# A change to a kernel

A Trainium2 kernel in Tile for eight cores. Each change is traced through the code before it is run; then its result is given, and at the end why.

## The inputs

From the reference program:

~~~python
kernel_name = 'mk_seq_preln_d1_jaxref_r2_aa6592'
_drawn_inputs = setup_float32
def setup_float32(seed: int=0):
    np.random.seed(seed)
    _w = jnp.asarray
    def _L0_attn_setup():
        import jax, jax.numpy as jnp
        import numpy as np
        BATCH, SEQ, D_MODEL = (4, 1024, 512)
        D_STATE, D_CONV = (16, 4)
        def _silu(u):
            return u * jax.nn.sigmoid(u)
        key = jax.random.key(0)
        ks = jax.random.split(key, 6)
        s = 0.02
        x = jax.random.normal(ks[0], (BATCH, SEQ, D_MODEL), jnp.float32)
        in_proj_w = jax.random.normal(ks[1], (2 * D_MODEL, D_MODEL), jnp.float32) * s
        conv_w = jax.random.normal(ks[2], (D_MODEL, D_CONV), jnp.float32) * s
        conv_b = jax.random.normal(ks[3], (D_MODEL,), jnp.float32) * s
        x_proj_w = jax.random.normal(ks[4], (2 * D_STATE + 1, D_MODEL), jnp.float32) * s
        A_log = jnp.log(jnp.broadcast_to(jnp.arange(1, D_STATE + 1, dtype=jnp.float32), (D_MODEL, D_STATE)))
        D_param = jnp.ones((D_MODEL,), jnp.float32)
        out_proj_w = jax.random.normal(ks[5], (D_MODEL, D_MODEL), jnp.float32) * s
        return {'x': x, 'in_proj_w': in_proj_w, 'conv_w': conv_w, 'conv_b': conv_b, 'x_proj_w': x_proj_w, 'A_log': A_log, 'D_param': D_param, 'out_proj_w': out_proj_w}
    _L0_attn_in = _L0_attn_setup()
    def _L0_ffn_setup():
        import jax, jax.numpy as jnp
        import numpy as np
        TOP_K = 2
        EPS = 1e-10
        key = jax.random.key(0)
        k1, k2, k3, k4 = jax.random.split(key, 4)
        B, S, H, E = (4, 1024, 512, 8)
        tokens = jax.random.normal(k1, (B, S, H), dtype=jnp.float32)
        router_w = jax.random.normal(k2, (E, H), dtype=jnp.float32) * (1.0 / np.sqrt(H))
        router_b = jax.random.normal(k3, (E,), dtype=jnp.float32) * 0.01
        expert_weights = jax.random.normal(k4, (E, H, H), dtype=jnp.float32) * (1.0 / np.sqrt(H))
        return {'tokens': tokens, 'router_w': router_w, 'router_b': router_b, 'expert_weights': expert_weights}
    _L0_ffn_in = _L0_ffn_setup()
    _d = {'L0_attn_x': _L0_attn_in['x'], 'L0_attn_in_proj_w': _L0_attn_in['in_proj_w'], 'L0_attn_conv_w': _L0_attn_in['conv_w'], 'L0_attn_conv_b': _L0_attn_in['conv_b'], 'L0_attn_x_proj_w': _L0_attn_in['x_proj_w'], 'L0_attn_A_log': _L0_attn_in['A_log'], 'L0_attn_D_param': _L0_attn_in['D_param'], 'L0_attn_out_proj_w': _L0_attn_in['out_proj_w'], 'L0_ffn_router_w': _L0_ffn_in['router_w'], 'L0_ffn_router_b': _L0_ffn_in['router_b'], 'L0_ffn_expert_weights': _L0_ffn_in['expert_weights']}
    _x0 = _d['L0_attn_x']
    _d['L0_attn_x'] = jax.random.normal(jax.random.fold_in(jax.random.key(0), 1), (8, 1024, 512), dtype=_x0.dtype)
    del _x0
    return _d
def setup_float32(seed=0):
    import zlib
    import numpy as np
    out = dict(_drawn_inputs(seed))
    spreads = {'L0_attn_D_param': (1.0, 0.6)}
    factors = {'L0_attn_in_proj_w': 2.886,
     'L0_attn_conv_w': 3.533,
     'L0_attn_conv_b': 3.38,
     'L0_attn_x_proj_w': 8.0,
     'L0_attn_A_log': 8.0,
     'L0_attn_out_proj_w': 2.727}
    for name, (base, spread) in spreads.items():
        noise = np.random.default_rng([zlib.crc32(name.encode()), seed]).standard_normal(out[name].shape)
        drawn = base * np.exp(spread * noise) if base else spread * noise
        out[name] = jnp.asarray(drawn.astype(out[name].dtype))
    for name, factor in factors.items():
        out[name] = (out[name] * factor).astype(out[name].dtype)
    return out
def setup_inputs():
    return {k: jnp.asarray(v).astype(jnp.bfloat16) for k, v in setup_float32(0).items()}
~~~

## The kernel

This version passes the check below.

~~~python
from contextlib import ExitStack
from concourse import mybir, bass
import concourse.tile as tile
from concourse.libnrt import PhysicalAddress, logical_to_physical_core_id, get_dma_mask_from_physical
BF = mybir.dt.bfloat16
F32 = mybir.dt.float32
U32 = mybir.dt.uint32
ALU = mybir.AluOpType
AF = mybir.ActivationFunctionType
ET = mybir.EngineType
L, D, NS, NE, DT = 1024, 512, 16, 8, 4
CHUNKS = [384, 384, 256]
PIECES = [3, 3, 1, 1]
LA, LAG, NDBD, NH, STAG = 9, 8, 32, 6, 12
LM = max(CHUNKS)
LN_EPS = 1e-5
EPS = 1e-10
def input_shard_spec():
    return {"L0_attn_x": (("core_a", "core_b", "hbm"), None, None)}
def route(arm, r_src, r_dst):
    base = arm.logical - arm.logical % 8
    s = logical_to_physical_core_id(base + r_src, arm.node_id_4)
    d = logical_to_physical_core_id(base + r_dst, arm.node_id_4)
    pa = PhysicalAddress.from_phys(d, node_id=arm.node_id_4)
    return pa, get_dma_mask_from_physical(s, d)
class Streams:
    def __init__(self):
        self.items = []
    def add(self, gen, delay=1):
        self.items.append([gen, delay])
    def tick(self):
        for it in list(self.items):
            it[1] -= 1
            if it[1] <= 0:
                try:
                    it[1] = next(it[0]) or 1
                except StopIteration:
                    self.items.remove(it)
    def drain(self, n=2000):
        while self.items:
            self.tick()
            n -= 1
            assert n, "streams stuck"
class Banks:
    def __init__(self, pool):
        self.pool, self.tags, self.live = pool, ["mm"], 0
    def free(self):
        return self.live < 2 * len(self.tags)
    def take(self, shape, dtype=F32):
        self.live += 1
        tag = self.tags[0]
        self.tags = self.tags[1:] + [tag]
        return self.pool.tile(shape, dtype, name=tag, tag=tag, bufs=2)
    def drop(self):
        self.live -= 1
def kernel(tc, ins, outs):
    nc = tc.nc
    V, A, P, T, S = nc.vector, nc.scalar, nc.gpsimd, nc.tensor, nc.sync
    x_in = ins["L0_attn_x"]
    out = outs[0]
    NCH = len(CHUNKS)
    NL = L // 128
    starts = [sum(CHUNKS[:i]) for i in range(NCH)]
    with (
        tc.sbuf_pool(name="const", bufs=1) as cp,
        tc.sbuf_pool(name="work", bufs=1) as wp,
        tc.psum_pool(name="psum", bufs=1) as pp,
        tc.tile_pool(name="dram", bufs=1, space=bass.MemoryType.DRAM) as dp,
    ):
        def w_tile(shape, dtype, name, bufs):
            return wp.tile(shape, dtype, name=name, tag=name, bufs=bufs)
        resp = [cp.tile([128, n, D], BF, name=f"x{i}") for i, n in enumerate(PIECES)]
        xt = res = [resp[i][:, j] for i, n in enumerate(PIECES) for j in range(n)]
        win = cp.tile([128, DT, 2 * D], BF, name="win")
        cw = cp.tile([128, DT, 4], BF, name="cw")
        cb = cp.tile([128, DT], BF, name="cb")
        alog = cp.tile([128, DT, NS], BF, name="alog")
        dpar = cp.tile([128, DT], BF, name="dpar")
        wxr = cp.tile([33, D], BF, name="wxr")
        wo = cp.tile([128, DT, D], BF, name="wo")
        rwr = cp.tile([NE, D], BF, name="rwr")
        rb = cp.tile([1, NE], BF, name="rb")
        wexp = cp.tile([128, NE, DT, D], BF, name="wexp")
        ident = cp.tile([128, 128], BF, name="ident")
        identf = cp.tile([128, 128], F32, name="identf")
        ones = cp.tile([128, 128], BF, name="ones")
        epst = cp.tile([128, 1], F32, name="epst")
        iota = cp.tile([128, 2, NE], F32, name="iota")
        carry = cp.tile([128, DT, NS], BF, name="carry")
        cbf = cp.tile([128, DT], F32, name="cbf")
        nega = cp.tile([128, DT, NS], F32, name="nega")
        cdiag = cp.tile([128, DT, 4, 128], BF, name="cdiag")
        ddiag = cp.tile([128, DT, 128], BF, name="ddiag")
        wx = cp.tile([128, DT, 33], BF, name="wx")
        rw = cp.tile([128, DT, NE], BF, name="rw")
        mhi = cp.tile([128, DT, NE], BF, name="mhi")
        mlo = cp.tile([128, DT, NE], BF, name="mlo")
        srep = cp.tile([128, NE], F32, name="srep")
        rbrep = cp.tile([128, NE], F32, name="rbrep")
        xrh = cp.tile([128, NL, NE], BF, name="xrh")
        xrl = cp.tile([128, NL, NE], BF, name="xrl")
        xs = cp.tile([128, DT, 4 + LM], BF, name="xs")
        banks = Banks(pp)
        bg = Streams()
        st = [dict() for _ in CHUNKS]
        live = {}
        x2live, kpos, moeq = [0], [0], [0]
        def load_x(t):
            S.dma_start(out=xt[t], in_=x_in[0, t * 128:(t + 1) * 128, :])
        def early_loads():
            for t in range(CHUNKS[0] // 128):
                load_x(t)
            S.dma_start_transpose(win[:, :, 0:D], ins["L0_attn_in_proj_w"][0:D, :])
            S.dma_start(out=wxr[:], in_=ins["L0_attn_x_proj_w"][:, :])
            S.dma_start(out=cw[:], in_=ins["L0_attn_conv_w"].rearrange("(t p) k -> p t k", p=128))
            with nc.allow_non_contiguous_dma(reason="small per-channel vectors"):
                S.dma_start(out=cb[:], in_=ins["L0_attn_conv_b"].rearrange("(t p) -> p t", p=128))
                S.dma_start(out=dpar[:], in_=ins["L0_attn_D_param"].rearrange("(t p) -> p t", p=128))
            S.dma_start(out=alog[:], in_=ins["L0_attn_A_log"].rearrange("(t p) n -> p t n", p=128))
            S.dma_start_transpose(win[:, :, D:2 * D], ins["L0_attn_in_proj_w"][D:2 * D, :])
            for t in range(CHUNKS[0] // 128, NL):
                load_x(t)
        lt = {}
        def late_loads():
            S.dma_start_transpose(wo[:], ins["L0_attn_out_proj_w"][:, :])
            lt["won"] = w_tile([128, DT, D], BF, "xe", 3)
            S.dma_start(out=lt["won"][:], in_=ins["L0_attn_out_proj_w"].rearrange("(t p) d -> p t d", p=128))
            S.dma_start(out=rwr[:], in_=ins["L0_ffn_router_w"][:, :])
            S.dma_start(out=rb[:], in_=ins["L0_ffn_router_b"].rearrange("(o e) -> o e", o=1))
            for h in range(2):
                lt["xT", h] = w_tile([128, DT, L // 2], BF, "xe", 3)
                S.dma_start_transpose(lt["xT", h][:], x_in[0, h * (L // 2):(h + 1) * (L // 2), :])
            for e in range(NE):
                S.dma_start(out=wexp[:, e], in_=ins["L0_ffn_expert_weights"][e].rearrange("(t p) d -> p t d", p=128))
        def early_consts():
            A.preload_act_table_set("natural_log_exp_and_others")
            P.memset(ident[:], 0.0)
            P.affine_select(out=ident[:], in_=ident[:], compare_op=ALU.not_equal, fill=1.0, base=0,
                            pattern=[[-1, 128]], channel_multiplier=1)
            P.memset(epst[:], LN_EPS)
            P.memset(ones[:], 1.0)
            P.memset(xs[:, :, 0:4], 0.0)
            for e in range(NE):
                P.memset(iota[:, :, e:e + 1], float(e))
            P.tensor_copy(identf[:], ident[:])
        def diag_consts():
            for dt in range(DT):
                P.affine_select(out=cdiag[:, dt], in_=cw[:, dt].unsqueeze(2).to_broadcast([128, 4, 128]),
                                compare_op=ALU.is_equal, fill=0.0, base=0, pattern=[[0, 4], [-1, 128]], channel_multiplier=1)
            P.affine_select(out=ddiag[:], in_=dpar[:].unsqueeze(2).to_broadcast([128, DT, 128]),
                            compare_op=ALU.is_equal, fill=0.0, base=0, pattern=[[0, DT], [-1, 128]], channel_multiplier=1)
        spare = []
        def spin(n):
            for _ in range(0 if x2live[0] > CHUNKS[-1] // 128 else n):
                T.matmul(spare[-1], ident[:], ident[:], start=True, stop=True)
        def need_bank():
            while not banks.free():
                yield 1
        def setup_router():
            yield from need_bank()
            ps = banks.take([128, DT, NE], BF)
            for dt in range(DT):
                T.transpose(ps[:, dt], rwr[:, dt * 128:(dt + 1) * 128], ident[0:NE, 0:NE])
            yield 1
            A.copy(rw[:], ps[:])
            banks.drop()
            yield 2
            yield from need_bank()
            ps = banks.take([128, DT + 2, NE])
            for dt in range(DT):
                for ot in range(DT):
                    T.matmul(ps[:, dt], lt["won"][:, ot, dt * 128:(dt + 1) * 128], rw[:, ot], start=ot == 0, stop=ot == DT - 1)
            for dt in range(DT):
                T.matmul(ps[:, DT], ones[:], rw[:, dt], start=dt == 0, stop=dt == DT - 1)
            T.matmul(ps[:, DT + 1], ones[0:1, :], rb[:], start=True, stop=True)
            yield 2
            A.copy(mhi[:], ps[:, 0:DT])
            A.copy(srep[:], ps[:, DT])
            A.copy(rbrep[:], ps[:, DT + 1])
            yield 1
            V.tensor_tensor(mlo[:], ps[:, 0:DT], mhi[:], ALU.subtract)
            banks.drop()
            yield 1
            yield from need_bank()
            ps = banks.take([128, NL, NE])
            for t in range(NL):
                h, o = divmod(t, NL // 2)
                for dt in range(DT):
                    T.matmul(ps[:, t], lt["xT", h][:, dt, o * 128:(o + 1) * 128], rw[:, dt], start=dt == 0, stop=dt == DT - 1)
                if t % 2:
                    yield 1
            yield 1
            A.copy(xrh[:], ps[:])
            yield 2
            V.tensor_tensor(xrl[:], ps[:], xrh[:], ALU.subtract)
            banks.drop()
        def head(c):
            first = c == 0
            Lc, l0 = CHUNKS[c], starts[c]
            NT = Lc // 128
            s = st[c]
            mv = w_tile([128, NT, 2], F32, "mv", 2)
            r = w_tile([128, NT], F32, "rstd", 2)
            for t in range(NT):
                bs = w_tile([128, 6], F32, "bs", 4)
                V.bn_stats(bs[:], xt[l0 // 128 + t])
                V.bn_aggr(mv[:, t], bs[:])
                yield 1
            yield 1
            while live.get("hold"):
                yield 1
            A.activation(r[:], mv[:, :, 1], AF.Ln, bias=epst[:])
            A.activation(r[:], r[:], AF.Exp, scale=-0.5)
            if first:
                A.preload_act_table_set("silu_and_others")
            yield 1
            xnT = w_tile([128, DT, Lc], BF, "xnT", 1)
            tps, xns = {}, {}
            for t in range(NT + 2):
                if t < NT:
                    xns[t] = w_tile([128, D], BF, "xn", 3)
                    V.tensor_scalar(xns[t][:], xt[l0 // 128 + t], mv[:, t, 0:1], r[:, t:t + 1], ALU.subtract, ALU.mult)
                if 1 <= t <= NT:
                    yield from need_bank()
                    if first:
                        spin(8)
                    tps[t - 1] = banks.take([128, DT, 128], BF)
                    for dt in range(DT):
                        T.transpose(tps[t - 1][:, dt], xns[t - 1][:, dt * 128:(dt + 1) * 128], ident[:])
                if t >= 2:
                    (V.tensor_copy if first and t % 2 else A.copy)(xnT[:, :, (t - 2) * 128:(t - 1) * 128], tps[t - 2][:])
                    banks.drop()
                yield 1
            if first:
                V.tensor_copy(cbf[:], cb[:])
                ps = banks.take([128, DT, 64], BF)
                for dt in range(DT):
                    T.transpose(ps[:, dt, 0:33], wxr[:, dt * 128:(dt + 1) * 128], ident[0:33, 0:33])
                V.tensor_copy(wx[:], ps[:, :, 0:33])
                banks.drop()
            else:
                Lp = CHUNKS[c - 1]
                V.tensor_copy(xs[:, :, 0:4], xs[:, :, Lp:Lp + 4])
            pend = None
            def evac():
                et, ps = pend
                (V.tensor_copy if first and et % 2 else A.copy)(xs[:, et, 4:4 + Lc], ps[:])
                banks.drop()
            def proj(off):
                yield from need_bank()
                ps = banks.take([128, Lc])
                for dt in range(DT):
                    T.matmul(ps[:], win[:, dt, off:off + 128], xnT[:, dt], start=dt == 0, stop=dt == DT - 1)
                    if dt == 1 and not first:
                        yield 1
                return ps
            for et in range(DT):
                ps = yield from proj(et * 128)
                if pend:
                    evac()
                pend = (et, ps)
                yield 1
            evac()
            yield 1
            xc = s["xc"] = w_tile([128, DT, Lc], BF, "xc", 3)
            zs = s["zs"] = w_tile([128, DT, Lc], BF, "zs", 3)
            def conv(et):
                yield from need_bank()
                ps = banks.take([128, Lc])
                for k in range(4):
                    T.matmul(ps[:], cdiag[:, et, k], xs[:, et, 1 + k:1 + k + Lc], start=k == 0, stop=k == 3)
                A.activation(xc[:, et], ps[:], AF.Silu, bias=cbf[:, et:et + 1])
                banks.drop()
            def zproj(et):
                yield from need_bank()
                ps = banks.take([128, Lc])
                for dt in range(DT):
                    T.matmul(ps[:], win[:, dt, D + et * 128:D + (et + 1) * 128], xnT[:, dt], start=dt == 0, stop=dt == DT - 1)
                A.activation(zs[:, et], ps[:], AF.Silu)
                banks.drop()
            def silus(fs):
                while live.get("hold"):
                    yield 1
                live["hold"] = True
                A.preload_act_table_set("silu_and_others")
                for f in fs:
                    for et in range(DT):
                        yield from f(et)
                        yield 1
                A.preload_act_table_set("natural_log_exp_and_others")
                live["hold"] = False
            if first:
                for et in range(DT):
                    yield from conv(et)
                A.preload_act_table_set("natural_log_exp_and_others")
                s["zgate"] = lambda: silus([zproj])
            else:
                yield from silus([conv, zproj])
            yield 1
            yield from need_bank()
            pr = banks.take([128, NT, 33])
            for t in range(NT):
                for dt in range(DT):
                    T.matmul(pr[:, t], xc[:, dt, t * 128:(t + 1) * 128], wx[:, dt], start=dt == 0, stop=dt == DT - 1)
            yield 1
            sq, sa = w_tile([128, NT, 1], F32, "sq", 2), w_tile([128, NT, 1], F32, "sa", 2)
            A.activation(sa[:], pr[:, :, 32:33], AF.Abs)
            A.activation(sa[:], sa[:], AF.Exp, scale=-1.0)
            A.activation(sa[:], sa[:], AF.Ln, bias=1.0)
            yield 2
            yield from need_bank()
            pc = banks.take([NS, Lc])
            for dt in range(DT):
                T.matmul(pc[:], wx[:, dt, NS:2 * NS], xc[:, dt], start=dt == 0, stop=dt == DT - 1)
            yield 1
            V.scalar_tensor_tensor(sq[:], pr[:, :, 32:33], 0.0, sa[:], ALU.max, ALU.add)
            dB = s["dB"] = w_tile([128, NS, NT], BF, "dB", 3)
            V.tensor_tensor(dB[:].rearrange("p n t -> p t n"), pr[:, :, 0:NS], sq[:].to_broadcast([128, NT, NS]), ALU.mult)
            banks.drop()
            ct = w_tile([NS, Lc], BF, "ct", 1)
            A.copy(ct[:], pc[:])
            banks.drop()
            cd = dp.tile([NS, Lc], BF, name=f"cd{c}")
            S.dma_start(out=cd[:], in_=ct[:])
            s["cd"], s["crep"] = cd, []
            bg.add(dbd_stream(c))
            bg.add(crep_stream(c))
            if first:
                bg.tick()
            yield 1
            yield from need_bank()
            dr = banks.take([128, Lc])
            for t in range(NT):
                T.matmul(dr[:, t * 128:(t + 1) * 128], sq[:, t].to_broadcast([128, 128]), identf[:], start=True, stop=True)
            xcT = s["xcT"] = w_tile([128, NT, D], BF, "xcT", 3)
            s["yg"] = w_tile([128, DT, Lc], BF, "yg", 2)
            def xtr(t):
                ps = banks.take([128, DT, 128], BF)
                for dt in range(DT):
                    T.transpose(ps[:, dt], xc[:, dt, t * 128:(t + 1) * 128], ident[:])
                return ps
            def xcp(t, ps):
                (V.tensor_copy if first else A.copy)(xcT[:, t], ps[:].rearrange("p a b -> p (a b)"))
                banks.drop()
            if first:
                A.activation(nega[:], alog[:], AF.Exp)
                V.tensor_scalar(nega[:], nega[:], -1.0, None, ALU.mult)
            yield 1
            o = 0 if first else 1
            dl = s["dl"] = w_tile([128, o + Lc], F32, "dl", 3)
            if o:
                A.mul(dl[:, 0:1], epst[:], 0.0)
            A.copy(dl[:, o:o + Lc], dr[:])
            banks.drop()
            yield 1
            for t in range(NT):
                yield from need_bank()
                ps = xtr(t)
                yield 1
                xcp(t, ps)
            s["ready"] = True
        def crep_stream(c):
            s = st[c]
            for n in range(0, NS, 2):
                while c and live.get("crepfree", 0) <= (c - 1) * 8 + n // 2 - 2:
                    yield 1
                cr = w_tile([128, 2, CHUNKS[c]], BF, "crep", 10)
                for j in range(2):
                    S.dma_start(out=cr[:, j], in_=s["cd"][n + j:n + j + 1, :].to_broadcast([128, CHUNKS[c]]))
                s["crep"].append(cr)
                if c:
                    yield 1
            if c == 0:
                late_loads()
        def dbd_stream(c):
            s = st[c]
            s["dbd"] = {}
            NT = CHUNKS[c] // 128
            for n in range(NS):
                while c * NS + n - NDBD >= live.get("dbdfree", 0):
                    yield 1
                db = w_tile([128, NT, 128], BF, "dbd", NDBD)
                P.affine_select(out=db[:], in_=s["dB"][:, n, :].unsqueeze(2).to_broadcast([128, NT, 128]),
                                compare_op=ALU.is_equal, fill=0.0, base=0,
                                pattern=[[0, NT], [-1, 128]], channel_multiplier=1)
                s["dbd"][n] = db
                if n >= 5 or c:
                    left = 64 * c - kpos[0] - 6
                    yield max(1, min(4, left // (NS - n))) if c else 1
        KEYS = [(c, dt, n) for c in range(NCH) for dt in range(DT) for n in range(NS)]
        NK = len(KEYS)
        def bgen(k):
            if k >= NK:
                return
            c, dt, n = KEYS[k]
            s, Lc = st[c], CHUNKS[c]
            while n not in s["dbd"]:
                bg.tick()
            b = live["b", k] = pp.tile([128, 512], F32, name="b", tag="b", bufs=2)
            o = 1 if c else 0
            if c:
                T.matmul(b[:, 0:1], ident[:], carry[:, dt, n:n + 1], start=True, stop=True)
            for t in range(Lc // 128):
                T.matmul(b[:, o + t * 128:o + (t + 1) * 128], s["xcT"][:, t, dt * 128:(dt + 1) * 128], s["dbd"][n][:, t], start=True, stop=True)
            if c == 0 and not banks.live:
                spare[0] = b[:, 384:512]
                spin(1)
            if dt == DT - 1:
                live["dbdfree"] = c * NS + n + 1
        daq = []
        def da_flush():
            for _ in range(2):
                if daq and not live.get("hold"):
                    da(daq.pop(0))
        def da(k):
            if k >= NK:
                return
            c, dt, n = KEYS[k]
            W = CHUNKS[c] + (c > 0)
            dA = live["dA", k] = w_tile([128, W], F32, "dA", LA + 2)
            A.activation(dA[:], st[c]["dl"][:, 0:W], AF.Exp, scale=nega[:, dt, n:n + 1])
        def scan(k):
            c, dt, n = KEYS[k]
            Lc = CHUNKS[c]
            if n % 2 == 0:
                live["h", k // 2] = live["hs", k // 2] = w_tile([128, 2, Lc + (c > 0)], BF, "h", NH)
            h = live["h", k // 2]
            W = Lc + (c > 0)
            V.tensor_tensor_scan(h[:, n % 2], live.pop(("dA", k))[:], live.pop(("b", k))[:, 0:W], 0.0, ALU.mult, ALU.add)
        def save(k):
            c, dt, n = KEYS[k]
            if n % 2 and c < NCH - 1:
                A.copy(carry[:, dt, n - 1:n + 1], live["hs", k // 2][:, :, CHUNKS[c] - (c == 0)])
            live.pop(("hs", k // 2), None)
        def hmul(k):
            c, dt, n = KEYS[k]
            hc = live["hc", k // 2] = w_tile([128, 2, CHUNKS[c]], BF, "hc", NH)
            E = V if k == NK - 1 else P
            E.tensor_tensor(hc[:], live.pop(("h", k // 2))[:, :, (c > 0):], st[c]["crep"][n // 2][:], ALU.mult)
            if dt == DT - 1:
                live["crepfree"] = c * 8 + n // 2 + 1
        def ysum(k):
            if not 0 <= k < NK:
                return
            c, dt, n = KEYS[k]
            if n == 0:
                live["y", c, dt] = pp.tile([128, CHUNKS[c]], F32, name="y", tag="y", bufs=2)
                T.matmul(live["y", c, dt][:], ddiag[:, dt], st[c]["xc"][:, dt], start=True, stop=False)
            y = live["y", c, dt]
            T.matmul(y[:], ident[:], live["hc", k // 2][:, n % 2], start=False, stop=n == NS - 1)
            if n == NS - 1:
                live["gate"] = (c, dt)
        def gate():
            if "gate" in live:
                c, dt = live.pop("gate")
                V.tensor_tensor(st[c]["yg"][:, dt], live.pop(("y", c, dt))[:], st[c]["zs"][:, dt], ALU.mult)
                if dt == DT - 1:
                    bg.add(post(c), 2)
        def chain(c, t, tail):
            s = st[c]
            gt = starts[c] // 128 + t
            ts = slice(t * 128, (t + 1) * 128)
            sm = lambda n, name, d=F32: w_tile([128, n], d, name, 3)
            while x2live[0] >= 2 and not tail:
                yield 1
            x2live[0] += 1
            xtag = "y" if tail else "x2"
            x2 = pp.tile([128, D], F32, name=xtag, tag=xtag, bufs=2)
            T.matmul(x2[:], ident[:], xt[gt], start=True, stop=False)
            for dt in range(DT):
                T.matmul(x2[:], s["yg"][:, dt, ts], wo[:, dt], start=False, stop=dt == DT - 1)
            yield 1
            yield from need_bank()
            lg = banks.take([128, NE])
            T.matmul(lg[:], ident[:], xrh[:, gt], start=True, stop=False)
            T.matmul(lg[:], ident[:], xrl[:, gt], start=False, stop=False)
            for dt in range(DT):
                T.matmul(lg[:], s["yg"][:, dt, ts], mhi[:, dt], start=False, stop=False)
                T.matmul(lg[:], s["yg"][:, dt, ts], mlo[:, dt], start=False, stop=dt == DT - 1)
            if tail:
                spin(16)
            yield 2
            bs, mv = w_tile([128, 6], F32, "bs2", 3), sm(2, "mv2")
            V.bn_stats(bs[:], x2[:])
            V.bn_aggr(mv[:], bs[:])
            yield 1
            while live.get("hold"):
                yield 1
            r, nmr, lt1, lgs = sm(1, "r2"), sm(1, "nmr"), sm(NE, "lt1"), sm(NE, "lgs")
            A.activation(r[:], mv[:, 1:2], AF.Ln, bias=epst[:])
            V.scalar_tensor_tensor(lt1[:], srep[:], mv[:, 0:1], lg[:], ALU.mult, ALU.subtract, reverse1=True)
            banks.drop()
            A.activation(r[:], r[:], AF.Exp, scale=-0.5)
            yield 1
            V.scalar_tensor_tensor(nmr[:], mv[:, 0:1], -1.0, r[:], ALU.mult, ALU.mult)
            V.scalar_tensor_tensor(lgs[:], lt1[:], r[:], rbrep[:], ALU.mult, ALU.add)
            yield 1
            xn = w_tile([128, D], BF, "xn2", 2)
            A.activation(xn[:], x2[:], AF.Identity, bias=nmr[:], scale=r[:])
            m8, ix, negm = sm(8, "m8"), sm(8, "ix", U32), sm(1, "negm")
            V.max(m8[:], lgs[:])
            if tail:
                spin(12)
            yield 1
            A.mul(negm[:], m8[:, 0:1], -1.0)
            V.max_index(ix[:], m8[:], lgs[:])
            yield from need_bank()
            tp = banks.take([128, DT, 128], BF)
            for ht in range(DT):
                T.transpose(tp[:, ht], xn[:, ht * 128:(ht + 1) * 128], ident[:])
            while live.get("hold"):
                yield 1
            ex, sz, e2 = sm(NE, "ex"), sm(2, "sz"), sm(2, "e2")
            A.activation(ex[:], lgs[:], AF.Exp, bias=negm[:], accum_out=sz[:, 1:2])
            A.activation(e2[:], m8[:, 0:2], AF.Exp, bias=negm[:], accum_out=sz[:, 0:1])
            mk = w_tile([128, 2, NE], F32, "mk", 3)
            yield 1
            V.tensor_tensor(mk[:], iota[:], ix[:, 0:2].unsqueeze(2).to_broadcast([128, 2, NE]), ALU.is_equal)
            xnT = w_tile([128, DT, 128], BF, "xn2T", 2)
            A.copy(xnT[:], tp[:])
            banks.drop()
            yield 1
            s_, Z = sz[:, 0:1], sz[:, 1:2]
            dm, g, cc, cf = sm(2, "dm"), sm(1, "g"), sm(2, "cc2"), sm(NE, "cf", BF)
            V.scalar_tensor_tensor(dm[:, 0:1], Z, EPS, s_, ALU.mult, ALU.add)
            V.scalar_tensor_tensor(dm[:, 1:2], dm[:, 0:1], EPS, s_, ALU.mult, ALU.max)
            yield 1
            V.reciprocal(dm[:], dm[:])
            if tail:
                spin(12)
            V.tensor_scalar(g[:], dm[:, 0:1], s_, EPS, ALU.mult, ALU.mult)
            V.tensor_scalar(cc[:], e2[:], dm[:, 1:2], None, ALU.mult)
            yield 1
            V.scalar_tensor_tensor(cc[:], cc[:], g[:], cc[:], ALU.mult, ALU.add)
            V.tensor_tensor(mk[:], mk[:], cc[:].unsqueeze(2).to_broadcast([128, 2, NE]), ALU.mult)
            yield 1
            V.tensor_tensor(cf[:], mk[:, 0], mk[:, 1], ALU.add)
            yield 1
            cr = w_tile([128, NE, 128], BF, "cr", 2)
            def crmm(hf):
                ps = banks.take([128, 4, 128])
                for j in range(4):
                    e = hf * 4 + j
                    T.matmul(ps[:, j], cf[:, e:e + 1].to_broadcast([128, 128]), ident[:], start=True, stop=True)
                return ps
            xes = []
            bg.add(moe(c, t, x2, xes, tail), 1)
            for hf in range(2):
                yield from need_bank()
                ps = crmm(hf)
                yield 1
                A.copy(cr[:, hf * 4:(hf + 1) * 4], ps[:])
                banks.drop()
                yield 1
                xe = w_tile([128, 4, DT, 128], BF, "xe", 3)
                V.tensor_tensor(xe[:], xnT[:].unsqueeze(1).to_broadcast([128, 4, DT, 128]),
                                cr[:, hf * 4:(hf + 1) * 4].unsqueeze(2).to_broadcast([128, 4, DT, 128]), ALU.mult)
                xes.append(xe)
        def moe(c, t, x2, xes, tail):
            gt = starts[c] // 128 + t
            step = 4 if tail else 2
            while moeq[0] != gt:
                yield 1
            for i0 in range(0, NE * DT, step):
                while i0 // (4 * DT) >= len(xes):
                    yield 1
                for i in range(i0, i0 + step):
                    e, ht = divmod(i, DT)
                    T.matmul(x2[:], xes[e // 4][:, e % 4, ht], wexp[:, e, ht], start=False,
                             stop=i == NE * DT - 1, skip_group_check=True)
                yield 1
            moeq[0] += 1
            yield 1
            A.copy(res[gt], x2[:])
            x2live[0] -= 1
            i = next(i for i in range(len(PIECES)) if pstart[i] + PIECES[i] > gt)
            if gt == pstart[i] + PIECES[i] - 1:
                gather(i)
        def post(c):
            tail = c == NCH - 1
            if tail:
                spare.append(pp.tile([128, 128], F32, name="b", tag="b", bufs=2)[:])
            for t in range(CHUNKS[c] // 128):
                bg.add(chain(c, t, tail), 1 + t * (3 if tail else STAG))
            yield 1
        pstart = [sum(PIECES[:i]) for i in range(len(PIECES))]
        recv = [dp.tile([7, 128, n, D], BF, name=f"recv{i}") for i, n in enumerate(PIECES)]
        link = []
        def gather(i):
            cc = link[0]
            rows = slice(pstart[i] * 128, (pstart[i] + PIECES[i]) * 128)
            for arm in tc.SwitchCoreId([ET.Pool, ET.SP], n=128):
                rank = arm.logical % 8
                if rank:
                    pa, mask = route(arm, rank, 0)
                    cc.remote_dma(recv[i][rank - 1], resp[i][:], remote_sem=cc.sems[i],
                                  pid=pa.pnc, routing_id=pa.rid, dma_engine_mask=mask)
                else:
                    if i == 0:
                        cc.wait_entry_barrier(synchronizes=[])
                    S.dma_start(out=out[0, rows, :].rearrange("(t p) f -> p t f", p=128), in_=resp[i][:])
                    n = sum(bin(route(arm, r, 0)[1]).count("1") for r in range(1, 8))
                    cc.wait_inc(cc.sems[i], n, acquire=[recv[i][:]])
                    for r in range(7):
                        S.dma_start(out=out[r + 1, rows, :].rearrange("(t p) f -> p t f", p=128), in_=recv[i][r])
        with tc.manual_schedule(engines={ET.Activation, ET.DVE, ET.PE, ET.Pool, ET.SP}), ExitStack() as stack:
            early_loads()
            early_consts()
            spare.append(pp.tile([128, 128], F32, name="b", tag="b", bufs=2)[:])
            spin(44)
            diag_consts()
            banks.tags = ["mm", "x2", "y"]
            for _ in head(0):
                pass
            while banks.tags[0] != "mm":
                banks.tags = banks.tags[1:] + banks.tags[:1]
            banks.tags = ["mm"]
            def zg():
                yield from st[0]["zgate"]()
                s0done.append(1)
            s0done = []
            def heads():
                while not s0done:
                    yield 1
                for c in range(1, NCH):
                    while c > 2 and KEYS[min(kpos[0], NK - 1)][0] < c - 2:
                        yield 1
                    yield from head(c)
            bg.add(zg(), 12)
            bg.add(setup_router(), 16)
            bg.add(heads(), 15)
            bgen(0)
            for k in range(LA):
                da(k)
            for k in range(NK + LAG + 1):
                if k < NK:
                    c, dt, n = KEYS[k]
                    kpos[0] = k
                    if k == 48:
                        link.append(stack.enter_context(tc.collective(
                            replica_groups=[list(range(8))], shared_outs=[t[:] for t in recv], sems=len(PIECES))))
                    if k + LA < NK:
                        cl = KEYS[k + LA][0]
                        while not st[cl].get("ready"):
                            bg.tick()
                    bgen(k + 1)
                    daq.append(k + LA)
                    da_flush()
                    while ("dA", k) not in live:
                        bg.tick()
                        da_flush()
                    scan(k)
                    if k % 2 == 0 and k:
                        save(k - 1)
                    if n % 2 == 1:
                        hmul(k)
                ysum(k - LAG)
                if k % 16 != (NS - 1 + LAG) % 16 or k >= NK:
                    if k % 16 == (NS + 1 + LAG) % 16 or k >= NK:
                        gate()
                if k < NK + 2:
                    bg.tick()
            bg.drain()
~~~

## The check

Each version is built for the chip and then run in the instruction-level simulator with its race detector on. The run must end, and the outputs must be finite and agree with the reference within bounds. A version can fail by a data race, a semaphore race, a deadlock, NaN or inf, wrong values, a read of memory that it has not written, or a refusal by the build. The simulator fills memory that was never written with NaN and refuses most reads of bytes that still belong to an earlier tile. Tile gives a tile its slot at its first write; tiles of one tag take their slots in the order in which the code first writes them, while other ready work may be reordered; a deadlock over slots is found when the kernel is built.

## Change 1, to the kernel above

~~~diff
--- before.py
+++ after.py
@@ -11,7 +11,7 @@
 L, D, NS, NE, DT = 1024, 512, 16, 8, 4
 CHUNKS = [384, 384, 256]
 PIECES = [3, 3, 1, 1]
-LA, LAG, NDBD, NH, STAG = 9, 8, 32, 6, 12
+LA, LAG, NDBD, NH, STAG = 12, 8, 28, 6, 12
 LM = max(CHUNKS)
 LN_EPS = 1e-5
 EPS = 1e-10
@@ -104,6 +104,7 @@
         bg = Streams()
         st = [dict() for _ in CHUNKS]
         live = {}
+        daq = []
         x2live, kpos, moeq = [0], [0], [0]
         def load_x(t):
             S.dma_start(out=xt[t], in_=x_in[0, t * 128:(t + 1) * 128, :])
@@ -153,6 +154,8 @@
         def spin(n):
             for _ in range(0 if x2live[0] > CHUNKS[-1] // 128 else n):
                 T.matmul(spare[-1], ident[:], ident[:], start=True, stop=True)
+        def lag(n):
+            yield n + min(4, (len(daq) + 1) // 2)
         def need_bank():
             while not banks.free():
                 yield 1
@@ -213,7 +216,7 @@
             A.activation(r[:], r[:], AF.Exp, scale=-0.5)
             if first:
                 A.preload_act_table_set("silu_and_others")
-            yield 1
+            yield from lag(1)
             xnT = w_tile([128, DT, Lc], BF, "xnT", 1)
             tps, xns = {}, {}
             for t in range(NT + 2):
@@ -286,7 +289,7 @@
                 for f in fs:
                     for et in range(DT):
                         yield from f(et)
-                        yield 1
+                        yield 1 + et % 2
                 A.preload_act_table_set("natural_log_exp_and_others")
                 live["hold"] = False
             if first:
@@ -307,7 +310,7 @@
             A.activation(sa[:], pr[:, :, 32:33], AF.Abs)
             A.activation(sa[:], sa[:], AF.Exp, scale=-1.0)
             A.activation(sa[:], sa[:], AF.Ln, bias=1.0)
-            yield 2
+            yield from lag(1)
             yield from need_bank()
             pc = banks.take([NS, Lc])
             for dt in range(DT):
@@ -362,9 +365,9 @@
         def crep_stream(c):
             s = st[c]
             for n in range(0, NS, 2):
-                while c and live.get("crepfree", 0) <= (c - 1) * 8 + n // 2 - 2:
+                while c and live.get("crepfree", 0) <= c * 8 + n // 2 - 9:
                     yield 1
-                cr = w_tile([128, 2, CHUNKS[c]], BF, "crep", 10)
+                cr = w_tile([128, 2, CHUNKS[c]], BF, "crep", 9)
                 for j in range(2):
                     S.dma_start(out=cr[:, j], in_=s["cd"][n + j:n + j + 1, :].to_broadcast([128, CHUNKS[c]]))
                 s["crep"].append(cr)
@@ -407,7 +410,6 @@
                 spin(1)
             if dt == DT - 1:
                 live["dbdfree"] = c * NS + n + 1
-        daq = []
         def da_flush():
             for _ in range(2):
                 if daq and not live.get("hold"):
@@ -491,7 +493,7 @@
             V.scalar_tensor_tensor(lt1[:], srep[:], mv[:, 0:1], lg[:], ALU.mult, ALU.subtract, reverse1=True)
             banks.drop()
             A.activation(r[:], r[:], AF.Exp, scale=-0.5)
-            yield 1
+            yield from lag(1)
             V.scalar_tensor_tensor(nmr[:], mv[:, 0:1], -1.0, r[:], ALU.mult, ALU.mult)
             V.scalar_tensor_tensor(lgs[:], lt1[:], r[:], rbrep[:], ALU.mult, ALU.add)
             yield 1
@@ -501,7 +503,7 @@
             V.max(m8[:], lgs[:])
             if tail:
                 spin(12)
-            yield 1
+            yield from lag(1)
             A.mul(negm[:], m8[:, 0:1], -1.0)
             V.max_index(ix[:], m8[:], lgs[:])
             yield from need_bank()
@@ -513,6 +515,7 @@
             ex, sz, e2 = sm(NE, "ex"), sm(2, "sz"), sm(2, "e2")
             A.activation(ex[:], lgs[:], AF.Exp, bias=negm[:], accum_out=sz[:, 1:2])
             A.activation(e2[:], m8[:, 0:2], AF.Exp, bias=negm[:], accum_out=sz[:, 0:1])
+            yield from lag(1)
             mk = w_tile([128, 2, NE], F32, "mk", 3)
             yield 1
             V.tensor_tensor(mk[:], iota[:], ix[:, 0:2].unsqueeze(2).to_broadcast([128, 2, NE]), ALU.is_equal)
@@ -551,7 +554,7 @@
                 yield 1
                 A.copy(cr[:, hf * 4:(hf + 1) * 4], ps[:])
                 banks.drop()
-                yield 1
+                yield from lag(1)
                 xe = w_tile([128, 4, DT, 128], BF, "xe", 3)
                 V.tensor_tensor(xe[:], xnT[:].unsqueeze(1).to_broadcast([128, 4, DT, 128]),
                                 cr[:, hf * 4:(hf + 1) * 4].unsqueeze(2).to_broadcast([128, 4, DT, 128]), ALU.mult)
~~~

### Trace

1. Hunks in order.
 - `LA` 9 to 12: tag `dA` gets LA+2 = 14 slots, and `ready` is tested 3 keys earlier. `NDBD` 32 to 28: tag `dbd`.
 - `daq = []` moves up; new generator `lag(n)` yields `n + min(4, (len(daq)+1)//2)`.
 - `head`: `lag(1)` after the rstd activations and after the softplus activations (there `yield 2`).
 - `silus`: `yield 1 + et % 2`, so `hold` lasts longer.
 - `crep_stream`: the guard constant changes, 9 slots instead of 10.
 - `chain`: `lag(1)` after r, after `V.max`, after ex/e2 (an extra yield) and before each `xe`. Touched: bank tag `mm`, tags `xe`, `xn2` and the small ones.

2. Space. dA +3·1540 = +4620 B; dbd −4·768 = −3072; crep −1536; net +12 B (+96 if padded to 32 B). Does the total still fit? Const is 65,980 B: wexp 32,768, resp and win 8192 each, wo and cdiag 4096 each, xs 3104, the rest 5532. Work is 142,612 B: dA 21,560, dbd 21,504, crep 13,824, xe 12,288, xc, zs, xcT and hc 9216 each, h 9240, yg 6144, dl 4620, cr 4096, xnT and xn 3072 each, xn2 and xn2T 2048 each, small ones 2232. Sum 208,592 B, about 210,300 padded. The Trainium skill gives about 208 KiB = 212,992 B usable, so it fits.

3. Slot counts. crep tile 8c+j reuses tile 8c+j−9; the stream proceeds when `crepfree` ≥ 8c+j−8, which is set after the last `hmul` of that tile. For c=1, j=7 this is hmul(61), before hmul(79) reads it. For c=2, j=7 it is hmul(125), used at 143. dbd tile 28 (c=1, n=12) waits for `dbdfree` ≥ 1, set by bgen(48). dA(k+12) reuses dA(k−2), scanned by then. These close. `daq` is bound before `lag` can run, and in head(0) it is empty.

4. The generators change the emission order, so ticks must be counted. Let T be the tick number; at first iteration k ends with T = k+1. zg starts at T12 and holds until T18 (yields 1,2,1,2). setup_router starts at T16 and holds a bank T23–T30. head(1) starts at T18: bn T18–20, r at T22. `daq` is 2 there, so lag is 2 and the transposes start at T24. At T26 both banks are taken, until T30; projections run T33–T40, evac T41. silus holds T42–T54.

5. At k=52, `KEYS[64]` is in chunk 1 and not ready, so the loop ticks from T53. `daq` stays at 10: pr T55, sa T56, lag 5, pc T61, streams added T62, dr T63, transposes T65–T67, ready T68. The tick of k=52 is then T69, so T = k+17.

6. head(2): r at T71 (k=54, daq 7, lag 5), loop T76–T79, projections T80–T87, evac T88, silus T89 to T101. So `hold` is set at the tick of k=72 and cleared at k=84. Iterations 73 to 84 block `da_flush`; `daq` reaches 12. dA(84) already exists (72+12), so no extra ticks arise.

7. Chains of chunk 0. ysum(63) runs at k=71, `gate()` at k=73, post at k=74; chain 0 starts at k=75, chain 1 (STAG 12) at k=87. Chain 0: lg at 76, bn at 78, then `while live.get("hold")` from 79 to 84. Could the banks lock up here, with chain 0 holding lg while silus needs one? Only one of two is held and conv/zproj drop theirs in the same tick, so no.

8. Chain 0 onward: r at 84 with daq 12, lag 5, so nmr at 89 and xn at 90. daq(90) = 6, lag 4: tp and ex at 94. daq(94) = 2, lag 2, then yield 1: xnT at 97. dm 98, reciprocal 99, 100, cf 101, cr 102, copy 103, first xe at 104, second at 106.

9. Chain 1: x2 at 87, lg at 88 (pr holds the other bank), r at 91 with daq 5, lag 4: 95; xn 96; lag 1: tp and ex 97 (chain 0 dropped its tp just before in that tick); mk 98; xnT 99; cf 103; cr 104; copy 105; first xe at 106, second at 108. The 12-tick stagger has shrunk to 2, since chain 0 sat through hold and the long lags.

10. Is the small-tile and xn2 use still sound? Two chains on 3 and 2 slots: it holds, and `x2live` keeps chain 2 out. The tag `xe` has `bufs` 3. After won and the two xT tiles the order is c0/xe0, c0/xe1, c1/xe0, c1/xe1; the fourth write, at k=108, needs the slot of c0/xe0.

11. Who reads c0/xe0 last? moe(0) emits two matmuls per tick from k=104, since `step` is 2; i = 0..15 use `xes[0]`, so ticks 104 to 111. The V write of c1/xe1 at tick 108 therefore stands before PE reads emitted at ticks 109–111.

12. Does that close a cycle or only cost a wait? All five engines are under `manual_schedule`, in emitted order. V: scan(108), xe write, scan(109). PE: bgen(111) at k=110 comes before the moe matmuls of ticks 110 and 111. Tag `b` has `bufs=2`, so bgen(111) reuses b(109), released by scan(109). Thus: xe write waits for the matmuls of tick 111; these stand behind bgen(111); that waits for scan(109); that stands behind the xe write. The Trainium skill describes VectorE's queue as strict FIFO and TensorE's matmuls as in program order. No engine can step out.

13. Cross-check on the earlier version: hold there ends at k=79, just when chain 0 reaches it, so the stagger stays 12. Its c0/xe0 is read over 91–98 and chain 1's second xe comes at 105. No cycle there, which agrees with its pass.

14. Margin: with the xe write at 110 or later there would be no cycle; the count gives 108. The remaining places: the tail chains run with `daq` empty, and activation sets keep the `hold` guards. Weighed: the slot cycle on `xe` against V and PE is fixed by the emitted order, not by timing on the chip, and is met when the kernel is built. The forecast is a deadlock, unless the tick count is off by two or more.

Verdict before the run: it deadlocks (chance of passing: 9 in 100).

### Result

The version deadlocked.

~~~text
concourse.bass_interp.DeadlockException: Deadlock detected!
Tile crep_2430 (needed by I-2431, InstDMACopy from kernel.py::372) is waiting for a slot of tag 'crep' (without tag= or offset=, a tile's tag is its name) of pool 'work' (bufs=9); all of that tag's slots are held by crep_1286, crep_1294, crep_1304, crep_1364, crep_1399, crep_1435, crep_1471, crep_1516, crep_2070.
Tile xe_2357 (needed by I-2358, InstTensorTensor from kernel.py::559) is waiting for a slot of tag 'xe' (without tag= or offset=, a tile's tag is its name) of pool 'work' (bufs=3); all of that tag's slots are held by xe_2275, xe_2319, xe_2321.
Tile b_2376 (needed by I-2377, InstMatmult from kernel.py::405) is waiting for a slot of tag 'b' (without tag= or offset=, a tile's tag is its name) of pool 'psum' (bufs=2); all of that tag's slots are held by b_2346, b_2363.
If the tiles on a line above must be live at the same time, raise bufs= for their tag or give some of them another tag.
Core 0, ins I-2370, InstTensorScalarPtr from kernel.py::431 deadlocked waiting for instruction I-2358, InstTensorTensor from kernel.py::559 to start in instruction I-2370
Core 0, ins I-2372, InstTensorTensor from kernel.py::441 deadlocked waiting for instruction I-2370, InstTensorScalarPtr from kernel.py::431 to complete in instruction I-2372
Core 0, ins I-2378, InstMatmult from kernel.py::407 deadlocked waiting for instruction I-2377, InstMatmult from kernel.py::405 to start in instruction I-2378
Core 0, ins I-2379, InstMatmult from kernel.py::407 deadlocked waiting for instruction I-2377, InstMatmult from kernel.py::405 to start in instruction I-2379
Core 0, ins I-2379, InstMatmult from kernel.py::407 deadlocked waiting for instruction I-2378, InstMatmult from kernel.py::407 to start in instruction I-2379
Core 0, ins I-2380, InstMatmult from kernel.py::407 deadlocked waiting for instruction I-2379, InstMatmult from kernel.py::407 to start in instruction I-2380
[cut]
~~~

## Trying a fix

Steps 10 to 12 found it: `xe_2357` is the fourth expert tile behind `xe_2275`, `xe_2319` and `xe_2321`; scan I-2370 stands behind it, and I-2377 waits for a `b` slot. The repair must emit the oldest tile's last read before reusing its slot, whatever delay `lag` gives.

~~~diff
--- before.py
+++ after.py
@@ -106,5 +106,5 @@
         live = {}
         daq = []
-        x2live, kpos, moeq = [0], [0], [0]
+        x2live, kpos, moeq, xelive = [0], [0], [0], [0]
         def load_x(t):
             S.dma_start(out=xt[t], in_=x_in[0, t * 128:(t + 1) * 128, :])
@@ -556,4 +556,7 @@
                 banks.drop()
                 yield from lag(1)
+                while xelive[0] >= 3:
+                    yield 1
+                xelive[0] += 1
                 xe = w_tile([128, 4, DT, 128], BF, "xe", 3)
                 V.tensor_tensor(xe[:], xnT[:].unsqueeze(1).to_broadcast([128, 4, DT, 128]),
@@ -572,4 +575,6 @@
                     T.matmul(x2[:], xes[e // 4][:, e % 4, ht], wexp[:, e, ht], start=False,
                              stop=i == NE * DT - 1, skip_group_check=True)
+                if (i0 + step) % (4 * DT) == 0:
+                    xelive[0] -= 1
                 yield 1
             moeq[0] += 1
~~~

The fourth `xe` write now follows, in emitted order, the sixteenth matmul on the oldest tile, so VectorE waits only for earlier PE work. The waiting chain holds no bank, and `moe` of the older chain can always advance, so the streams cannot stick. Space is unchanged. The `crep_2430` wait looks like a consequence of the stalled scans, since its guard follows emitted `hmul` calls. A second fault hidden behind this one remains the main risk. Chance of passing: 85 in 100.

The patched version passed the check.

The run confirms that the slot cycle is gone and that no second fault stops the build or simulation; the patched version was not run on a chip. The guard cures the fault for the check. It gives up the early emission of chain 1's second `xe`, which moves from tick 108 to 112, and keeps every delay and slot count of the change.

## Why change 1 failed

Under `manual_schedule` each engine keeps emission order, so a write may take a slot only after the matmuls that release it are emitted, or when no work before them needs that engine's later instructions. In the first kernel the same three `xe` slots sufficed because chain 0's first tile was used up before chain 1's second was written.

On a chip. The build stops while the instructions are being ordered, so no program exists and nothing reaches a chip.

The trace in hindsight. Steps 10 to 12 decided it, on the tick counts of 4 to 9; those recount correctly to ticks 104, 106, 106 and 108.

Step 13 is wrong by one: "Its c0/xe0 is read over 91–98". With r at k=79, transposes come at 82, xnT at 83, cr at 88 and the first `xe` at 90, so the reads span 90–97. Its "the stagger stays 12" is also off: chain 1 waits a tick for a bank, so first `xe` writes fall at 90 and 103, 13 apart. Chain 1's 105 is right, so no cycle still follows.

Step 4's "the transposes start at T24" is also one early: T24 only normalizes the first tile, and `if 1 <= t <= NT` puts the first transpose at T25. The later counts do not change, since the next transpose waits for a bank until T30 in any case.

Step 14's limit of 110 recounts correctly. The patched version, with the same slot counts, passes, which supports step 2's space total.

To carry over. When yields are added to interleaved generators under a manual schedule, recount when each slot's next write is emitted against its last reads, and check whether those reads queue behind work that needs the writing engine's later instructions.
